# A change to a kernel

A Trainium2 kernel in raw Bass. Each change is traced through the code before it is run; then its result is given, and at the end why.

## The inputs

From the reference program:

~~~python
kernel_name = 'mk_gnn_ffn_d2_gnn_r8_5fb8da'
~~~

The reference program's inputs, by name, type and shape:

~~~text
x: float32 [6250, 256]
src: int32 [100000]
dst: int32 [100000]
L0_gnn_weight: float32 [256, 256]
L0_gnn_attn_l: float32 [4, 64]
L0_gnn_attn_r: float32 [4, 64]
L0_ffn_router_w1: float32 [256, 128]
L0_ffn_router_b1: float32 [128]
L0_ffn_router_w2: float32 [128, 6]
L0_ffn_router_b2: float32 [6]
L0_ffn_expert_w1: float32 [6, 256, 256]
L0_ffn_expert_b1: float32 [6, 256]
L0_ffn_expert_w2: float32 [6, 256, 256]
L0_ffn_expert_b2: float32 [6, 256]
L0_ffn_expert_w3: float32 [6, 256, 256]
L0_ffn_expert_b3: float32 [6, 256]
L1_gnn_W: float32 [256, 256]
L1_gnn_att_src: float32 [4, 64]
L1_gnn_att_dst: float32 [4, 64]
L1_gnn_bias: float32 [256]
L1_ffn_Wg: float32 [256, 8]
L1_ffn_bg: float32 [8]
L1_ffn_W1: float32 [8, 256, 1024]
L1_ffn_b1: float32 [8, 1024]
L1_ffn_W2: float32 [8, 1024, 256]
L1_ffn_b2: float32 [8, 256]
~~~

## The kernel

This version passes the check below. Parts that the changes do not touch are left out, as marked.

~~~python
import concourse.bass as bass
from concourse import mybir
from contextlib import ExitStack
F32 = mybir.dt.float32
I32 = mybir.dt.int32
F32R = mybir.dt.float32r
BF16 = mybir.dt.bfloat16
ALU = mybir.AluOpType
ACT = mybir.ActivationFunctionType
AX = mybir.AxisListType
P = 128
NODES, DIM = 6250, 256
# ... lines 13 to 21 left out
MT = 256
SUB = MT // P
# ... lines 24 to 34 left out
OFFS = (0, 6 * P, 12 * P)
# ... lines 36 to 46 left out
def lift(eng, sems):
    for s in sems:
        eng.sem_inc(s, 1)
def freed(eng, sem, n):
    eng.wait_ge(sem, n + 1)
# ... lines 52 to 62 left out
def gnn_moe(nc, out, x, src, dst, L0_gnn_weight, L0_gnn_attn_l, L0_gnn_attn_r, L0_ffn_router_w1, L0_ffn_router_b1, L0_ffn_router_w2, L0_ffn_router_b2, L0_ffn_expert_w1, L0_ffn_expert_b1, L0_ffn_expert_w2, L0_ffn_expert_b2, L0_ffn_expert_w3, L0_ffn_expert_b3, L1_gnn_W, L1_gnn_att_src, L1_gnn_att_dst, L1_gnn_bias, L1_ffn_Wg, L1_ffn_bg, L1_ffn_W1, L1_ffn_b1, L1_ffn_W2, L1_ffn_b2):
    with ExitStack() as whole:
        K = Shared()
        K.nc = nc
        def tools(stack, tag):
            def sb(name, shape, dt=F32):
                return stack.enter_context(nc.sbuf_tensor(f"{tag}_{name}", shape, dt))
            def pb(name, shape, dt=F32):
                return stack.enter_context(nc.psum_tensor(f"{tag}_{name}", shape, dt))
# ... lines 72 to 75 left out
            def sem(name, software=False):
                if software:
                    return whole.enter_context(nc.semaphore(f"{tag}_{name}"))
# ... lines 79 to 82 left out
            return sb, pb, sem
# ... lines 84 to 89 left out
        sb, pb, sem = tools(whole, "g")
# ... lines 91 to 124 left out
        K.rawL = sb("raw_last", [P, (H1 // P) * DIM])
# ... lines 126 to 131 left out
        project(K, "a0", "load", x=x, gat_weights=(L0_gnn_weight, L0_gnn_attn_r, L0_gnn_attn_l))
# ... lines 133 to 138 left out
def setup(K, src, dst):
    nc = K.nc
    with ExitStack() as stack:
        sb, pb, sem = K.tools(stack, "s")
# ... lines 143 to 221 left out
class EdgeRanges:
# ... lines 223 to 228 left out
        self.last = sb("last", [TILES, 1])
# ... lines 230 to 239 left out
    def load(self, gp):
        K = self.K
        gp.dma_start(self.lo[:, :], K.GR[0:1, :].rearrange("o g -> (o g)").partition_broadcast(TILES)).then_inc(self.ranges_in, 16)
        gp.dma_start(self.hi[:, :], K.GR[1:2, :].rearrange("o g -> (o g)").partition_broadcast(TILES)).then_inc(self.ranges_in, 16)
        K.nc.gpsimd.iota(self.idx[:, :], pattern=[[1, NGRAN]], base=0, channel_multiplier=0,
                         allow_small_or_imprecise_dtypes=True).then_inc(self.index_made, 1)
# ... lines 246 to 252 left out
    def spans(self, v):
        nc, K = self.K.nc, self.K
        lo, hi, idx, first, last, span, cnt, cmp = self.lo, self.hi, self.idx, self.first, self.last, self.span, self.cnt, self.cmp
# ... lines 256 to 268 left out
        ch.link(nc.vector.tensor_scalar(cnt[:, :], cnt[:, :], span[:, 0:1], 1.0, ALU.subtract, ALU.max))
# ... lines 270 to 273 left out
    def table(self, v):
# ... lines 275 to 281 left out
        ch.mark(nc.vector.tensor_tensor(K.ET[0:1, :, 2], inc[0:1, :], row[0:1, :, 1], ALU.subtract))
def project(K, tag, pre, x=None, gat_weights=None, router=None, gate=None):
    nc = K.nc
    with ExitStack() as stack:
        sb, pb, sem = K.tools(stack, tag)
        routed = not gat_weights
        if pre == "load":
            edges = EdgeRanges(K, sb, sem)
            x_in = sem("x_in", software=True)
        NC = DIM + 8 if gat_weights else (E0 if router else E1)
# ... lines 292 to 302 left out
        else:
            bias = sb("bias", [P, NC])
            E = NC
# ... lines 306 to 309 left out
            pad = sb("pad", [P, 2, SUB, wide])
# ... lines 311 to 318 left out
            before = sb("before", [P, E], BF16)
# ... lines 320 to 325 left out
            pr = pb("pr", [P, 512])
        if router:
# ... lines 328 to 330 left out
            pR = [pb(f"pR{n}", [P, 512]) for n in range(2)]
# ... lines 332 to 340 left out
        pT = [pb(f"pT{n}", [P, 512]) for n in range(2)]
        pO = [pb(f"pO{n}", [P, 512]) for n in range(2)]
# ... lines 343 to 361 left out
        o_ready = sem("o_ready")
# ... lines 363 to 380 left out
        lifts = (rows_used, o_ready, pT_ready, y_kept, pO_ready, yT_ready, rh_ready, og_free)
        if routed:
# ... lines 383 to 391 left out
            half = sb("half", [P, 1])
# ... lines 393 to 395 left out
        def tables(ch):
# ... lines 397 to 400 left out
            if router:
                V.tensor_tensor(WT[:, :, 1:2], WT[:, :, 1:2], WT[:, :, 0:1], ALU.subtract).then_inc(exp_in, 1)
# ... lines 403 to 417 left out
            ch.mark(V.tensor_reduce(half[:, :], c2[:, 1:NT], AX.X, ALU.add))
            ch.mark(V.tensor_reduce(final[:, :], ended[:, :], AX.X, ALU.add))
            ch.link(V.tensor_reduce(te[:, :, 0:1], cj[:, :, :], AX.X, ALU.add))
            ch.mark(V.tensor_copy(K.LAST[:, :], half[:, :]))
# ... lines 422 to 443 left out
        def tiles(t, n):
            return slice(t, t + n) if isinstance(t, int) else bass.ds(t, n)
        with nc.Block() as block:
            @block.sync
            def _(sp):
# ... lines 449 to 454 left out
                elif router:
# ... lines 456 to 459 left out
                    sp.dma_start(bias[:, :], b2.partition_broadcast(P)).then_inc(w_in, 16)
                else:
                    wg, bg = gate
                    sp.dma_start(w[:, :, :], wg.rearrange("(k p) n -> p k n", p=P)).then_inc(w_in, 16)
                    sp.dma_start(bias[:, :], bg.partition_broadcast(P)).then_inc(w_in, 16)
                if gate:
                    K.weights["e1"].load_biases(sp)
                if pre == "load":
                    K.weights["e0"].load_biases(sp)
                if routed:
                    if gate:
                        with sp.Fori(0, TRIPS - 1) as i:
                            r0 = sp.snap(i * (BODY * P))
                            freed(sp, y_kept, i * BODY + BODY)
                            sp.sem_inc(passed, 1)
                            sp.dma_start(K.out[bass.ds(r0, BODY * P), :].rearrange("(t p) c -> p t c", p=P),
                                         K.X[:, bass.ds(i * BODY, BODY), :]).then_inc(stored, 16)
                            sp.wait_ge(stored, sp.snap(i * 16 + 16))
# ... lines 478 to 486 left out
                    for e, r0 in enumerate([*ends, E * CAP]):
                        at = slice(r0, r0 + MT) if e == E else bass.ds(r0, MT)
                        sp.dma_start(XS[at, :].rearrange("(s p) d -> p s d", p=P), pad[:, e % 2, :, :]).then_inc(padded, 16)
                    sp.wait_ge(padded, 16 * (E + 1))
                def store(i):
                    r0, half = i * (BODY * P), (i % 2) * BODY
                    if not isinstance(i, int):
                        r0, half = sp.snap(r0), sp.snap(half)
                        rows, part = bass.ds(r0, BODY * P), bass.ds(half, BODY)
                    else:
                        rows, part = slice(r0, r0 + BODY * P), slice(half, half + BODY)
                    n_st = (i + 1) * (32 if pre == "load" else 16)
                    if not isinstance(i, int):
                        n_st = sp.snap(n_st)
                    freed(sp, o_ready, i * BODY + BODY)
                    if pre == "load":
# ... lines 503 to 508 left out
                def free(i):
                    sp.wait_ge(o_ready, i * BODY + (BODY + 2) if isinstance(i, int) else sp.snap(i * BODY + (BODY + 2)))
                    sp.sem_inc(og_free, 1)
                if pre == "load":
                    with sp.Fori(0, TRIPS) as i:
                        store(i)
                        with sp.If(i < TRIPS - 1):
# ... lines 516 to 527 left out
            def _(gp):
                lift(gp, lifts)
                if routed:
                    nc.gpsimd.iota(token[:, :], pattern=[[P, TILES]], base=0, channel_multiplier=1,
                                   allow_small_or_imprecise_dtypes=True).then_inc(token_made, 1)
                    nc.gpsimd.iota(pad[:, :, :, TO].rearrange("p e s -> p (e s)"), pattern=[[P, 2 * SUB]], base=2 * NODEROWS if router else NODEROWS,
                                   channel_multiplier=1, allow_small_or_imprecise_dtypes=True).then_inc(pad_made, 1)
                def gather(i):
                    for j in range(BODY):
                        t = i * BODY + j
                        freed(gp, rows_used, max(0, t - BODY + 1))
                        gp.indirect_dma_start(rows[:, j, :], None, K.T0,
                                              bass.IndirectOffsetOnAxis(ap=K.dstI[:, t:t + 1], axis=0)).then_inc(gathered[j], 16)
                        gp.indirect_dma_start(left[:, j, :], None, K.AL,
                                              bass.IndirectOffsetOnAxis(ap=K.srcI[:, t:t + 1], axis=0)).then_inc(gathered[j], 16)
                def scatter(i, k):
# ... lines 544 to 547 left out
                    for t in range(i * BODY, (i + 1) * BODY):
                        gp.indirect_dma_start(XS, bass.IndirectOffsetOnAxis(ap=K.POS[:, t, k:k + 1], axis=0),
                                              Y[:, t, :], None).then_inc(sent[k], 16)
                if pre == "load":
                    def load(i, to, rows):
                        gp.dma_start(to, rows.rearrange("(t p) d -> p t d", p=P)).then_inc(x_in, 16)
                        gp.wait_ge(x_in, i * 16 + 16)
                    load(0, K.X[:, 0:BODY, :], x[0:BODY * P, :])
                    edges.load(gp)
                    with gp.Fori(1, TRIPS - 1) as i:
                        load(i, K.X[:, bass.ds(i * BODY, BODY), :], x[bass.ds(gp.snap(i * (BODY * P)), BODY * P), :])
                    full = (TILES - 1) * P
                    load(TRIPS - 1, K.X[:, (TRIPS - 1) * BODY:TILES - 1, :], x[(TRIPS - 1) * BODY * P:full, :])
# ... lines 561 to 578 left out
            def _(v):
# ... lines 580 to 588 left out
                if routed:
                    for part in (slice(0, TO),) if router else (slice(0, TO), slice(TO + 1, wide)):
# ... lines 591 to 599 left out
                def update(i):
                    t0 = i * BODY
                    per = {None: 0, "load": 0, "attn0": 6 + 2 * BODY, "combine": BODY}[pre] + BODY
                    ch = Chain(v, chain, i * per)
                    if pre == "load":
                        v.wait_ge(x_in, i * 16 + (32 if isinstance(i, int) and i == TRIPS - 1 else 16))
                        v.sem_inc(passed, 1)
                    if pre == "attn0":
# ... lines 608 to 612 left out
                        nc.vector.tensor_tensor(z[:, :, :], z[:, :, :], z1[:, :, :].to_broadcast([P, BODY, 4]),
                                                ALU.subtract).then_inc(z_ready, 1)
# ... lines 615 to 654 left out
                def norm(i):
# ... lines 656 to 662 left out
                    for j in range(BODY):
                        nc.vector.tensor_scalar(yg[:, j, :], K.X[:, tiles(t0 + j, 1), :].rearrange("p o d -> p (o d)"),
                                                mv[:, j, 0:1], rstd[:, j, :], ALU.subtract, ALU.mult).then_inc(y_ready, 1)
                placing = 25 if router else 27
                def place(i):
# ... lines 668 to 671 left out
                    V.tensor_tensor(lg[:, :, :], pO[0][:, 0:BODY * E].rearrange("p (t e) -> p t e", e=E),
                                    bias[:, :].rearrange("p (o e) -> p o e", o=1).to_broadcast([P, BODY, E]), ALU.add).then_inc(o_ready, 1)
                    freed(v, o_ready, i + 1)
# ... lines 675 to 678 left out
                    if router:
                        ch.link(V.tensor_reduce(r[:, :, :], lg[:, :, :], AX.X, ALU.max))
                        V.tensor_tensor(p[:, :, :], lg[:, :, :], r[:, :, :].to_broadcast(te), ALU.subtract).then_inc(exp_in, 1)
# ... lines 682 to 697 left out
                    if gate:
                        V.tensor_tensor(gap[:, :, :], top[:, :, 1:2], top[:, :, 0:1], ALU.subtract).then_inc(gap_in, 1)
# ... lines 700 to 722 left out
                    if router and (not isinstance(i, int) or i > 0):
# ... lines 724 to 729 left out
                def trip(i):
                    if not isinstance(i, int) or i + 1 < TRIPS:
# ... lines 732 to 734 left out
                    if not isinstance(i, int) or i + 2 < TRIPS:
# ... lines 736 to 740 left out
                if pre == "load":
# ... lines 742 to 751 left out
                if pre == "load":
# ... lines 753 to 758 left out
            def _(act):
                def deviations(i):
# ... lines 761 to 764 left out
                    nc.scalar.activation(std[:, :, :], mv[:, :, 1:2], ACT.Sqrt, bias=K.eps[:, 0:1]).then_inc(std_ready, 1)
# ... lines 766 to 769 left out
                with act.Fori(0, TRIPS) as i:
                    t0 = i * BODY
                    half = act.snap((i % 2) * BODY) if gat_weights else None
                    def take(j):
                        if gat_weights:
                            if j == 0:
                                with act.If(i > 1):
# ... lines 777 to 779 left out
                            if pre != "load":
                                nc.scalar.activation(K.AD[:, bass.ds(t0 + j, 1), :].rearrange("p o d -> p (o d)"),
                                                     pO[j % 2][:, DIM:DIM + 8], ACT.Copy)
                            nc.scalar.activation(og[:, bass.ds(half + j, 1), :].rearrange("p o d -> p (o d)"), pO[j % 2][:, 0:NC], ACT.Copy).then_inc(o_ready, 1)
                    def hidden(j):
                        act.wait_ge(pR_ready, i * BODY + j + 1)
                        nc.scalar.activation(rhT[:, j, :], pR[j % 2][:, 0:P], ACT.Relu, bias=rb1[:, 0:1]).then_inc(rh_ready, 1)
                    freed(act, pO_ready, i if routed else i * BODY)
                    for j in range(BODY):
                        freed(act, pT_ready, i * BODY + j + 1)
                        nc.scalar.activation(yT[:, j, :, :].rearrange("p k m -> p (k m)"), pT[j % 2][:, 0:KC * P],
                                             ACT.Copy).then_inc(yT_ready, 1)
                        if not gat_weights:
                            nc.scalar.activation(Y[:, bass.ds(t0 + j, 1), 0:DIM].rearrange("p o d -> p (o d)"), yg[:, j, :],
                                                 ACT.Copy).then_inc(y_kept, 1)
# ... lines 795 to 799 left out
                        if gate and j == BODY - 3:
                            with act.If(i > 0):
                                shares(i)
                        if j == BODY - 2:
                            with act.If(i < TRIPS - 1):
# ... lines 805 to 817 left out
            def _(pe):
# ... lines 819 to 824 left out
                def outputs(i, j, left, right, n):
                    if gat_weights:
                        freed(pe, o_ready, i * BODY + max(0, j - 1))
                    elif j == 0:
                        freed(pe, o_ready, i)
                    out = pO[j % 2][:, 0:NC] if gat_weights else pO[0][:, j * NC:(j + 1) * NC]
                    for k in range(n):
                        last = nc.tensor.matmul(out, left(k), right(k), start=(k == 0), stop=(k == n - 1))
# ... lines 833 to 856 left out
                def trip(i):
                    for j in range(BODY + 2):
# ... lines 859 to 864 left out
                        if routed and j == 2 and not isinstance(i, int):
# ... lines 866 to 878 left out
class Weights:
    def __init__(self, K, tag, sem, E, H, first, last, middle=None):
        HC = H // P
# ... lines 882 to 887 left out
        self.raw = {"a": K.rawA[:, 0:n].rearrange("p (k h) -> p k h", k=KC),
                    "l": K.rawL[:, 0:HC * DIM].rearrange("p (k d) -> p k d", k=HC)}
        self.bias = {"a": K.BA[:, 0:E * HC], "l": K.BL[:, 0:E, :]}
        if middle:
            self.raw["m"] = K.rawA[:, n:n + HC * H].rearrange("p (k h) -> p k h", k=HC)
            self.bias["m"] = K.BA[:, E * HC:2 * E * HC]
        self.of = {k: (w.rearrange("e k h -> (e k) h"), rows[k]) for k, (w, _) in given.items()}
        self.bias_of = {k: b for k, (_, b) in given.items()}
        self.loaded = {k: sem(f"{tag}_loaded_{k}", software=True) for k in given}
        self.biases = sem(f"{tag}_biases", software=True)
        self.n_biases = len(given)
    def load(self, gp, k, e):
        w, rows = self.of[k]
        if isinstance(e, int):
            at = slice(e * rows, (e + 1) * rows)
        else:
            row = self.nc.s_assert_within(gp.snap(e * rows), 0, w.shape[0] - rows, skip_runtime_bounds_check_because=
                                          "an expert's successor is loaded only where there is one")
            at = bass.ds(row, rows)
        gp.dma_start(self.raw[k], w[at, :].rearrange("(k p) h -> p k h", p=P)).then_inc(self.loaded[k], 16)
    def load_first(self, gp):
        for k in self.of:
            self.load(gp, k, 0)
    def load_biases(self, sp):
        for k, b in self.bias_of.items():
            if k == "l":
                sp.dma_start(self.bias[k], b.partition_broadcast(P)).then_inc(self.biases, 16)
            else:
                sp.dma_start(self.bias[k], b.rearrange("e (c p) -> p (e c)", p=P), allow_slow_non_contiguous=True).then_inc(self.biases, 16)
def experts(K, tag, E, H, func, deep):
    nc = K.nc
# ... lines 919 to 924 stand in the diff
        sb, pb, sem = K.tools(stack, tag)
        def parts(name, shape):
# ... lines 927 to 933 stand in the diff
        to_all = sb("to_all", [P, NT, SUB], I32)
        picked = sb("picked", [P, SUB, 2])
        share = sb("share", [P, NT, SUB])
        scaled = sb("scaled", [P, SUB, DIM])
        to = [sb(f"to{b}", [P, SUB], I32) for b in range(2)]
        xT = [parts(f"xT{b}", [P, KC, MT]) for b in range(2)]
        full = [sb(f"full{n}", [P, MT]) for n in range(4)]
        hT = [parts(f"hT{b}", [P, HC, MT]) for b in range(2)]
        mT = [parts(f"mT{b}", [P, HC, MT]) for b in range(2)] if deep else None
# ... lines 943 to 949 stand in the diff
        x_high = sem("x_high")
        x_in = [sem(f"x_in{b}") for b in range(2)]
        to_ready = sem("to_ready")
        pX_ready = sem("pX_ready")
        xT_ready = sem("xT_ready")
        picked_ready = sem("picked_ready")
        share_ready = sem("share_ready")
        scaled_ready = sem("scaled_ready")
        f_ready, fh_ready, fl_ready = sem("f_ready"), sem("fh_ready"), sem("fl_ready")
        m_ready, mh_ready, ml_ready = sem("m_ready"), sem("mh_ready"), sem("ml_ready")
        tile_done = sem("tile_done")
        o_ready = sem("o_ready")
        sent = [sem(f"sent{s}", software=True) for s in range(SUB)]
        passed = sem("passed")
        ob_free = sem("ob_free")
        def unit_done(eng, sem, g):
            eng.wait_ge(sem, g + 1 + RING)
        def slot_free(eng, sem, g):
            eng.wait_ge(sem, g + 1)
        def field(eng, t, c, top):
            at = slice(t, t + 1) if isinstance(t, int) else bass.ds(t, 1)
            return eng.value_load(K.TE[0:1, at, c:c + 1].rearrange("o a b -> o (a b)"), min_val=0, max_val=top)
        def expert(eng, t):
            return field(eng, t, 0, E - 1)
        def begins(eng, t):
            return eng.If(field(eng, t, 2, 1) > 0)
        def last_pair(eng):
            return eng.value_load(K.LAST[0:1, 0:1], min_val=1, max_val=(NT - 1) // 2 - 1)
        def columns(w, p):
            n = H // NP
            return w[:, :, p * n:(p + 1) * n]
# ... lines 981 to 986 stand in the diff
                lift(gp, (wl_split, ob_free, ob_free))
                def landed(n):
                    for s in range(SUB):
                        gp.wait_ge(sent[s], n * 16)
# ... lines 991 to 997 stand in the diff
                        at = bass.IndirectOffsetOnAxis(ap=to[b][:, s:s + 1], axis=0)
                        if deep:
                            gp.indirect_dma_start(K.YS, at, ob[b][:, s, :], None).then_inc(sent[s], 16)
                        else:
                            gp.indirect_dma_start(K.out, at, ob[b][:, s, :], None, bounds_check=NODES - 1, oob_is_err=False,
                                                  compute_op=ALU.add).then_inc(sent[s], 16)
                def next_first(e):
                    freed(gp, wa_split, (e + 1) * NP)
                    gp.sem_inc(passed, 1)
                    with gp.If(e < E - 1):
                        W.load(gp, "a", e + 1)
                def next_middle(e):
                    freed(gp, wm_split, e + 1)
                    gp.sem_inc(passed, 1)
                    with gp.If(e < E - 1):
                        W.load(gp, "m", e + 1)
                def split_last(e):
# ... lines 1015 to 1023 stand in the diff
                    with gp.If(e < E - 1):
                        W.load(gp, "l", e + 1)
                def trip(i, b):
                    t = i * 2 + b
                    freed(gp, tile_done, t + 1)
# ... lines 1029 to 1039 stand in the diff
                            next_first(expert(gp, t + 2))
                    if b == 0:
                        with gp.If(i > 0):
                            landed(t)
                            gp.sem_inc(ob_free, 1)
                    else:
                        landed(t)
                        gp.sem_inc(ob_free, 1)
                    scatter(t, b)
                split_last(0)
                for w, done, n in (("a", wa_split, NP), ("l", wl_split, NP), ("m", wm_split, 1)):
# ... lines 1051 to 1056 stand in the diff
                last = last_pair(gp)
                with gp.Fori(0, gp.snap(last + 1)) as i:
                    trip(i, 0)
                    trip(i, 1)
                landed(last * 2 + 2)
            @block.sync
            def _(sp):
                def rows(i, b):
                    t = i * 2 + b
                    r0 = field(sp, t, 1, BLANK)
                    if not isinstance(i, int) or i > 0:
                        freed(sp, to_ready, t - 1)
                    sp.dma_start(xs[b][:, :, :], XS[bass.ds(r0, MT), :].rearrange("(s p) d -> p s d", p=P)).then_inc(x_in[b], 16)
                rows(0, 0)
                rows(0, 1)
                last = last_pair(sp)
                with sp.Fori(1, sp.snap(last + 1)) as i:
                    rows(i, 0)
                    rows(i, 1)
                for b in range(D):
                    rows(last + 1, b)
                K.clear_last(sp)
            @block.tensor
            def _(pe):
                def product(out, left, right, start, stop):
                    nc.tensor.matmul(out, left[0], right[0], start=start, stop=False)
                    nc.tensor.matmul(out, left[0], right[1], start=False, stop=False)
                    return nc.tensor.matmul(out, left[1], right[0], start=False, stop=stop)
                def turn(t, q, b):
                    pe.wait_ge(x_in[b], q * 16 + 16)
                    if not isinstance(t, int) or t >= 2:
                        freed(pe, xT_ready, t - 1)
                    for s in range(SUB):
                        for k in range(KC):
                            last = nc.tensor.transpose(pX[b][:, k, s * P:(s + 1) * P], xs[b][:, s, k * P:(k + 1) * P], K.ident[:, :])
                    last.then_inc(pX_ready, 1)
                def first(t, b):
                    e = expert(pe, t)
                    freed(pe, xT_ready, t + 1)
                    for u in range(HC):
                        if u % (HC // NP) == 0:
                            freed(pe, wa_split, e * NP + (u // (HC // NP) + 1))
                        slot_free(pe, fh_ready, t * HC + u)
                        for k in range(KC):
                            last = product(pH[u % RING][:, 0:MT], [w[:, k, u * P:(u + 1) * P] for w in WA],
                                           [x[:, k, :] for x in xT[b]], k == 0, k == KC - 1)
                        last.then_inc(f_ready, 1)
                def middle(t, b):
                    e = expert(pe, t)
                    unit_done(pe, fl_ready, t * HC + (HC - 1))
                    freed(pe, wm_split, e + 1)
                    for u in range(HC):
                        slot_free(pe, mh_ready, t * HC + u)
                        for k in range(HC):
                            last = product(pH[2 + u][:, 0:MT], [w[:, k, u * P:(u + 1) * P] for w in WM],
                                           [h[:, k, :] for h in hT[b]], k == 0, k == HC - 1)
                        last.then_inc(m_ready, 1)
# ... lines 1114 to 1127 stand in the diff
                    if begin:
                        first(r + D, (b + D) % 2)
                    if begin and begin != "last":
                        turn(r + (D + 2), i + (b + D + 2) // 2, (b + D) % 2)
                    if between:
                        middle(r + 1, (b + 1) % 2)
                    if end:
                        final(r, b)
                lift(pe, (pX_ready, f_ready, m_ready, tile_done))
                last = last_pair(pe)
                turn(0, 0, 0)
                turn(1, 0, 1)
                if deep:
                    trip(-1, 0, True, False, False)
                trip(-1, 1, True, deep, False)
                with pe.Fori(0, last) as i:
                    trip(i, 0, True, deep, True)
                    trip(i, 1, True, deep, True)
                trip(last, 0, False if deep else "last", deep, True)
                trip(last, 1, False, False, True)
            @block.scalar
            def _(act):
                def highs(w, t, before, done):
                    e = 0 if isinstance(t, int) and t == 0 else expert(act, t)
                    act.wait_ge(W.loaded[w], e * 16 + 16)
                    raw, to, signal = (rawA, WA[0], wa_high) if w == "a" else (rawM, WM[0], wm_high)
                    if not isinstance(t, int) or t > 0:
                        freed(act, done, t * HC)
                    act.sem_inc(passed, 1)
                    for p in range(NP):
                        nc.scalar.activation(columns(to, p), columns(raw, p), ACT.Copy).then_inc(signal, 1)
                def units(t, b, to, bias, base, ready, h_done, l_done, used):
                    e = expert(act, t)
                    freed(act, *used)
                    for u in range(HC):
                        freed(act, ready, t * HC + (u + 1))
                        slot_free(act, l_done, t * HC + u)
                        at = bias[:, bass.ds(e * HC + u, 1)]
                        n = base + u % RING
                        nc.scalar.activation(full[n][:, :], pH[n][:, 0:MT], func, bias=at)
                        nc.scalar.activation(to[b][0][:, u, :], pH[n][:, 0:MT], func, bias=at).then_inc(h_done, 1)
                def x_highs(t, b):
                    freed(act, pX_ready, t + 1)
# ... lines 1171 to 1183 stand in the diff
                    if begin and begin != "last":
                        x_highs(r + (D + 1), (b + D + 1) % 2)
                    if begin:
                        t = r + D
                        used = (tile_done, t - 1) if not deep else (m_ready, (t - 1) * HC)
                        if isinstance(t, int):
                            used = (tile_done, 0)
                        units(t, (b + D) % 2, hT, W.bias["a"], 0, f_ready, fh_ready, fl_ready, used)
                    if begin and begin != "last":
                        with begins(act, r + (D + 1)):
                            highs("a", r + (D + 1), None, f_ready)
                    if between:
                        t = r + 1
                        used = (tile_done, 0) if isinstance(t, int) else (tile_done, t - 1)
                        units(t, (b + 1) % 2, mT, W.bias["m"], 2, m_ready, mh_ready, ml_ready, used)
                    if between and begin:
# ... lines 1200 to 1209 stand in the diff
                    highs("m", 0, None, m_ready)
                x_highs(0, 0)
                last = last_pair(act)
                if deep:
                    trip(-1, 0, True, False, False)
                trip(-1, 1, True, deep, False)
                with act.Fori(0, last) as i:
                    trip(i, 0, True, deep, True)
                    trip(i, 1, True, deep, True)
                trip(last, 0, False if deep else "last", deep, True)
                trip(last, 1, False, False, True)
            @block.vector
            def _(v):
                V = nc.vector
                def x_out(t, b):
                    v.wait_ge(x_high, t + 1)
                    V.tensor_tensor(xT[b][1][:, :, :], pX[b][:, :, :], xT[b][0][:, :, :], ALU.subtract).then_inc(xT_ready, 1)
                def lows(w, t):
                    e = 0 if isinstance(t, int) and t == 0 else expert(v, t)
                    raw, (high, low), high_done, split = (rawA, WA, wa_high, wa_split) if w == "a" else (rawM, WM, wm_high, wm_split)
                    for p in range(NP):
                        v.wait_ge(high_done, e * NP + (p + 1))
                        V.tensor_tensor(columns(low, p), columns(raw, p), columns(high, p), ALU.subtract).then_inc(split, 1)
                def units(t, b, to, base, h_done, l_done):
                    for u in range(HC):
                        unit_done(v, h_done, t * HC + u)
                        V.tensor_tensor(to[b][1][:, u, :], full[base + u % RING][:, :], to[b][0][:, u, :], ALU.subtract).then_inc(l_done, 1)
                def shares(t, b):
                    at = slice(t, t + 1) if isinstance(t, int) else bass.ds(t, 1)
                    freed(v, pX_ready, t + 1)
                    if deep:
                        V.tensor_copy(to_all[:, at, :].rearrange("p o s -> p (o s)"), xs[b][:, :, TO]).then_inc(to_ready, 1)
                        return
                    e = expert(v, t)
                    freed(v, share_ready, t)
                    V.scalar_tensor_tensor(picked[:, :, :], xs[b][:, :, WHICH:WHICH + 2], K.iota[:, bass.ds(e, 1)], xs[b][:, :, SHARE:SHARE + 2],
                                           ALU.is_equal, ALU.mult).then_inc(picked_ready, 1)
                    v.wait_ge(picked_ready, t + 1)
                    V.tensor_reduce(share[:, at, :].rearrange("p o s -> p (o s)").rearrange("p (s o) -> p s o", o=1),
                                    picked[:, :, :], AX.X, ALU.add).then_inc(share_ready, 1)
                    V.tensor_copy(to_all[:, at, :].rearrange("p o s -> p (o s)"), xs[b][:, :, TO]).then_inc(to_ready, 1)
                def o_out(t, b):
                    e = expert(v, t)
                    v.wait_ge(ob_free, t + 1)
                    freed(v, to_ready, t + 1)
                    V.tensor_copy(to[b][:, :], to_all[:, bass.ds(t, 1), :].rearrange("p o s -> p (o s)"))
                    if deep:
# ... lines 1257 to 1266 stand in the diff
                def trip(i, b, begin, between, end):
                    r = i * 2 + b
                    if begin and begin != "last":
                        x_out(r + (D + 1), (b + D + 1) % 2)
                    if begin:
                        units(r + D, (b + D) % 2, hT, 0, fh_ready, fl_ready)
                    if begin and begin != "last":
                        shares(r + (D + 2), (b + D) % 2)
                        with begins(v, r + (D + 1)):
                            lows("a", r + (D + 1))
                    if between:
                        units(r + 1, (b + 1) % 2, mT, 2, mh_ready, ml_ready)
                    if between and begin:
                        with begins(v, r + 2):
# ... lines 1281 to 1287 stand in the diff
                lows("a", 0)
                if deep:
                    lows("m", 0)
                x_out(0, 0)
                shares(0, 0)
                shares(1, 1)
                last = last_pair(v)
                if deep:
                    trip(-1, 0, True, False, False)
                trip(-1, 1, True, deep, False)
                with v.Fori(0, last) as i:
                    trip(i, 0, True, deep, True)
                    trip(i, 1, True, deep, True)
                trip(last, 0, False if deep else "last", deep, True)
                trip(last, 1, False, False, True)
def attention(K, bias_in):
    nc = K.nc
    J = range(len(CHUNKS))
    with ExitStack() as stack:
        sb, pb, sem = K.tools(stack, "at")
        gm = sb("gm", [P, HEADS])
        gt = sb("gt", [P, HEADS])
        adm = sb("adm", [P, TILES, 8])
        exs = sb("exs", [P, TILES, HEADS])
        pm = sem("pm")
# ... lines 1313 to 1315 left out
        with nc.Block() as block:
            @block.vector
            def _(v):
# ... lines 1319 to 1331 left out
                ch.link(V.tensor_tensor(exs[:, :, :], exs[:, :, :], adm[:, :, 4:8], ALU.subtract))
                V.tensor_scalar(exs[:, :, :], exs[:, :, :], 0.0, None, ALU.min).then_inc(self_z, 1)
            @block.gpsimd
            def _(gp):
                gp.wait_ge(gm_ready, 1)
                nc.gpsimd.partition_all_reduce(gt[:, :], gm[:, :], P, bass.bass_isa.ReduceOp.max).then_inc(gm_all, 1)
# ... lines 1338 to 1350 left out
        bias = sb("bias", [P, DIM])
        res = sb("res", [P, DIM])
        rec = sb("rec", [P, HEADS])
        pAd = [pb(f"pAd{j}", [P, 512]) for j in J]
        pAgg = pb("pAgg", [P, 512])
        pIds = pb("pIds", [P, 512])
        TI = pIds[:, 0:P]
        pEx = [pIds[:, P + j * 64:P + (j + 1) * 64] for j in J]
        pTr = [pb(f"pTr{h}", [P, 512]) for h in range(2)]
# ... lines 1360 to 1381 left out
        def tile_steps(eng, t):
            at = slice(t, t + 1) if isinstance(t, int) else bass.ds(t, 1)
            n = eng.value_load(K.ET[0:1, at, 1:2].rearrange("o a b -> o (a b)"), min_val=1, max_val=MAXSTEPS)
            s0 = eng.value_load(K.ET[0:1, at, 2:3].rearrange("o a b -> o (a b)"), min_val=0, max_val=TILES * MAXSTEPS)
            return n, s0
        with nc.Block() as block:
            @block.sync
            def _(sp):
                sp.dma_start(bias[:, :], bias_in.partition_broadcast(P)).then_inc(bias_ld, 16)
                with sp.Fori(0, TILES) as t:
                    n, s0 = tile_steps(sp, t)
                    base = sp.value_load(K.ET[0:1, bass.ds(t, 1), 0:1].rearrange("o a b -> o (a b)"), min_val=0, max_val=EDGES - GRAN)
                    r0 = sp.snap(t * P)
                    freed(sp, own_used, t)
                    sp.dma_start(own[:, :], K.T1[bass.ds(r0, P), :]).then_inc(own_in, 16)
                    with sp.Fori(0, n) as g:
                        s = sp.snap(s0 + g)
                        e0 = nc.s_assert_within(sp.snap(base + g * SE), 0, EDGES, skip_runtime_bounds_check_because=
                                                "a step begins before its tile's last edge, and SE edges of padding follow the last")
                        at = [sp.snap(e0 + OFFS[j]) for j in J]
                        for j in J:
                            ne = CHUNKS[j] * P
                            freed(sp, scored[j], s)
                            sp.dma_start(idx[j][:, :], K.SRCP[bass.ds(at[j], ne)].rearrange("(p c) -> p c", p=P)).then_inc(src_in[j], 16)
                            freed(sp, onehots[j], s)
                            sp.dma_start(dcol[j][:, :], K.DSTP[bass.ds(at[j], ne)].rearrange("(p c) -> p c", p=P)).then_inc(dst_in[j], 16)
                K.clear_last(sp)
            @block.gpsimd
            def _(gp):
                lift(gp, lifts)
                n, s0 = tile_steps(gp, TILES - 1)
                with gp.Fori(0, gp.snap(s0 + n)) as s:
                    for j in J:
# ... lines 1415 to 1417 left out
                        for c in range(CHUNKS[j]):
                            gp.indirect_dma_start(G[j][:, c, :], None, K.T1,
                                                  bass.IndirectOffsetOnAxis(ap=idx[j][:, c:c + 1], axis=0)).then_inc(gathered[j], 16)
            @block.vector
            def _(v):
# ... lines 1423 to 1430 left out
                def scores(ch, s, j):
# ... lines 1432 to 1437 left out
                    ch.link(V.tensor_tensor(Z[j][:, :, :], Z[j][:, :, :], ad[:, :, 4:8], ALU.subtract))
# ... lines 1439 to 1460 left out
                def finalize(ch, t):
# ... lines 1462 to 1466 left out
                    ch.link(V.tensor_tensor(res[:, :], res[:, :], bias[:, :], ALU.add))
                    Xt = K.X[:, bass.ds(t, 1), :].rearrange("p o d -> p (o d)")
                    ch.mark(V.scalar_tensor_tensor(Xt, res[:, :], 0.0, Xt, ALU.max, ALU.add))
                def tile(t, before):
# ... lines 1471 to 1473 left out
                    V.tensor_copy(cur[:, :], adm[:, bass.ds(t, 1), :].rearrange("p o k -> p (o k)")).then_inc(cur_ready, 1)
                    ch.settle()
                    first_group(ch, s0)
                    if not isinstance(t, int):
                        absorb(s0)
                        finalize(ch, t - 1)
                    ex_t = exs[:, bass.ds(t, 1), :].rearrange("p o h -> p (o h)")
# ... lines 1481 to 1487 left out
                    assert ch.n == START + STEP + (0 if isinstance(t, int) else END)
                    with v.If(n > 1):
                        with v.Fori(1, n) as g:
                            s = v.snap(s0 + g)
# ... lines 1492 to 1503 left out
                s = v.snap(s0 + n)
# ... lines 1505 to 1508 left out
            def _(act):
                def keep_turned(s, j):
                    for h, (a, z) in enumerate(((0, 3), (3, CHUNKS[j]))):
                        act.wait_ge(turned, s * (2 * NJ) + (2 * j + h + 1))
                        nc.scalar.activation(OT[j][:, a:z, :].rearrange("n c p -> n (c p)"), pTr[h][:, 0:(z - a) * P],
                                             ACT.Copy).then_inc(ot_ready, 1)
# ... lines 1515 to 1520 left out
                with act.Fori(0, act.snap(s0 + n)) as s:
# ... lines 1522 to 1528 left out
            def _(pe):
# ... lines 1530 to 1548 left out
                with pe.Fori(0, TILES) as t:
# ... lines 1550 to 1552 left out
                    with pe.Fori(0, n) as g:
                        s = pe.snap(s0 + g)
# ... lines 1555 to 1583 left out
~~~

## The check

Each version is built for the chip and then run in the instruction-level simulator with its race detector on. The run must end, and the outputs must be finite and agree with the reference within bounds. A version can fail by a data race, a semaphore race, a deadlock, NaN or inf, wrong values, a read of memory that it has not written, or a refusal by the build. The simulator fills memory that was never written with NaN and refuses most reads of bytes that still belong to an earlier tile.

## Change 1, to the kernel above

~~~diff
--- before.py
+++ after.py
@@ -919,6 +919,7 @@
     HC = H // P
     D = 2 if deep else 1
     RING = 2 if deep else 4
+    AHEAD = SUB if deep else 0
     NP = 1 if deep else 2
     W = K.weights[tag]
     with ExitStack() as stack:
@@ -927,7 +928,8 @@
             return [sb(f"{name}_{part}", shape, F32R) for part in ("high", "low")]
         WA = parts("WA", [P, KC, H])
         WM = parts("WM", [P, HC, H]) if deep else None
-        WL = parts("WL", [P, HC, DIM])
+        NL = 2 if deep else 1
+        WL = parts("WL", [P, NL * HC, DIM])
         rawA, rawM, rawL = W.raw["a"], W.raw.get("m"), W.raw["l"]
         XS = K.XS[tag]
         xs = [sb(f"xs{b}", [P, SUB, WIDE0 if deep else WIDE1]) for b in range(2)]
@@ -943,7 +945,9 @@
         ob = [sb(f"ob{b}", [P, SUB, DIM]) for b in range(2)]
         pX = [pb(f"pX{b}", [P, KC, MT]) for b in range(2)]
         pH = [pb(f"pH{n}", [P, 512]) for n in range(4)]
-        pO = [pb(f"pO{n}", [P, 512]) for n in range(2)]
+        pO = [pb(f"pO{n}", [P, SUB, DIM]) for n in range(2)]
+        def result(b, s):
+            return pO[b][:, s, :] if deep else pO[s][:, 0, :]
         wa_high, wa_split = sem("wa_high"), sem("wa_split")
         wm_high, wm_split = sem("wm_high"), sem("wm_split")
         wl_high, wl_split = sem("wl_high"), sem("wl_split")
@@ -981,6 +985,11 @@
         def blocks(w, p):
             n = HC // NP
             return w[:, p * n:(p + 1) * n, :]
+        def half(w, e):
+            if not deep:
+                return w
+            at = slice(e % 2 * HC, (e % 2 + 1) * HC) if isinstance(e, int) else bass.ds((e % 2) * HC, HC)
+            return w[:, at, :]
         with nc.Block() as block:
             @block.gpsimd
             def _(gp):
@@ -991,7 +1000,7 @@
                     gp.sem_inc(passed, 1)
                 def scatter(t, b):
                     for s in range(SUB):
-                        freed(gp, o_ready, t * SUB + (s + 1))
+                        freed(gp, o_ready, t * SUB + (s + 1 + AHEAD))
                         if not deep and s > 0:
                             gp.wait_ge(sent[s - 1], t * 16 + 16)
                         gp.sem_inc(passed, 1)
@@ -1015,9 +1024,10 @@
                     gp.wait_ge(W.loaded["l"], e * 16 + 16)
                     gp.sem_inc(passed, 1)
                     for p in range(NP):
-                        nc.gpsimd.tensor_copy(blocks(WL[0], p), blocks(rawL, p)).then_inc(wl_high, 1)
+                        high, low = (blocks(half(w, e), p) for w in WL)
+                        nc.gpsimd.tensor_copy(high, blocks(rawL, p)).then_inc(wl_high, 1)
                         gp.wait_ge(wl_high, e * NP + (p + 1))
-                        nc.gpsimd.tensor_tensor(blocks(WL[1], p), blocks(rawL, p), blocks(WL[0], p), ALU.subtract).then_inc(wl_split, 1)
+                        nc.gpsimd.tensor_tensor(low, blocks(rawL, p), high, ALU.subtract).then_inc(wl_split, 1)
                 def next_last(e):
                     freed(gp, wl_split, (e + 1) * NP)
                     gp.sem_inc(passed, 1)
@@ -1029,11 +1039,14 @@
                     gp.sem_inc(passed, 1)
                     with begins(gp, t + 1):
                         e = expert(gp, t + 1)
-                        split_last(e)
-                        next_last(e)
                         if deep:
+                            with gp.If(e < E - 1):
+                                split_last(gp.snap(e + 1))
+                                next_last(gp.snap(e + 1))
                             next_middle(e)
                         else:
+                            split_last(e)
+                            next_last(e)
                             next_first(e)
                     if deep:
                         with begins(gp, t + 2):
@@ -1051,6 +1064,10 @@
                     if w != "m" or deep:
                         gp.wait_ge(done, n + 1)
                         W.load(gp, w, 1)
+                if deep:
+                    split_last(1)
+                    gp.wait_ge(wl_split, 3)
+                    W.load(gp, "l", 2)
                 if deep:
                     with begins(gp, 1):
                         next_first(expert(gp, 1))
@@ -1114,14 +1131,15 @@
                 def final(t, b):
                     e = expert(pe, t)
                     act_in = (mT if deep else hT)[b]
+                    at = [pe.snap((e % 2) * HC + k) for k in range(HC)] if deep else None
                     unit_done(pe, ml_ready if deep else fl_ready, t * HC + (HC - 1))
                     freed(pe, o_ready if deep else scaled_ready, t * SUB)
-                    for k in range(HC):
-                        if k % (HC // NP) == 0:
+                    for n in range(HC * SUB):
+                        k, s = (n % HC, n // HC) if deep else (n // SUB, n % SUB)
+                        if s == 0 and k % (HC // NP) == 0:
                             freed(pe, wl_split, e * NP + (k // (HC // NP) + 1))
-                        for s in range(SUB):
-                            last = product(pO[s][:, 0:DIM], [a[:, k, s * P:(s + 1) * P] for a in act_in],
-                                           [w[:, k, :] for w in WL], k == 0, k == HC - 1)
+                        right = [w[:, bass.ds(at[k], 1), :].rearrange("p o d -> p (o d)") if deep else w[:, k, :] for w in WL]
+                        last = product(result(b, s), [a[:, k, s * P:(s + 1) * P] for a in act_in], right, k == 0, k == HC - 1)
                     last.then_inc(tile_done, 1)
                 def trip(i, b, begin, between, end):
                     r = i * 2 + b
@@ -1171,13 +1189,13 @@
                     if not isinstance(t, int) or t >= 2:
                         freed(act, f_ready, (t - 1) * HC)
                     nc.scalar.activation(xT[b][0][:, :, :], pX[b][:, :, :], ACT.Copy).then_inc(x_high, 1)
-                def scale(t):
+                def scale(t, b):
                     at = slice(t, t + 1) if isinstance(t, int) else bass.ds(t, 1)
                     freed(act, o_ready, t * SUB)
                     freed(act, share_ready, t + 1)
                     freed(act, tile_done, t + 1)
                     for s in range(SUB):
-                        nc.scalar.activation(scaled[:, s, :], pO[s][:, 0:DIM], ACT.Copy,
+                        nc.scalar.activation(scaled[:, s, :], result(b, s), ACT.Copy,
                                              scale=share[:, at, s:s + 1].rearrange("p o s -> p (o s)")).then_inc(scaled_ready, 1)
                 def trip(i, b, begin, between, end):
                     r = i * 2 + b
@@ -1200,10 +1218,10 @@
                         with begins(act, r + 2):
                             highs("m", r + 2, None, m_ready)
                     if end and not deep:
-                        scale(r)
+                        scale(r, b)
                 act.sem_inc(fh_ready, RING)
                 act.sem_inc(mh_ready, RING)
-                lift(act, (scaled_ready,))
+                lift(act, (scaled_ready,) * (1 + SUB))
                 act.wait_ge(W.biases, 16 * W.n_biases)
                 highs("a", 0, None, f_ready)
                 if deep:
@@ -1257,10 +1275,10 @@
                         freed(v, tile_done, t + 1)
                     for s in range(SUB):
                         if deep:
-                            V.tensor_tensor(ob[b][:, s, :], pO[s][:, 0:DIM], W.bias["l"][:, bass.ds(e, 1), :].rearrange("p o d -> p (o d)"),
+                            V.tensor_tensor(ob[b][:, s, :], result(b, s), W.bias["l"][:, bass.ds(e, 1), :].rearrange("p o d -> p (o d)"),
                                             ALU.add).then_inc(o_ready, 1)
                             continue
-                        freed(v, scaled_ready, t * SUB + (s + 1))
+                        freed(v, scaled_ready, t * SUB + (s + 1 + SUB))
                         V.scalar_tensor_tensor(ob[b][:, s, :], W.bias["l"][:, bass.ds(e, 1), :].rearrange("p o d -> p (o d)"),
                                                share[:, bass.ds(t, 1), s:s + 1].rearrange("p o s -> p (o s)"), scaled[:, s, :],
                                                ALU.mult, ALU.add).then_inc(o_ready, 1)
@@ -1281,7 +1299,7 @@
                             lows("m", r + 2)
                     if end:
                         o_out(r, b)
-                lift(v, (wa_split, wm_split, xT_ready, share_ready, to_ready, o_ready))
+                lift(v, (wa_split, wm_split, xT_ready, share_ready, to_ready) + (o_ready,) * (1 + AHEAD))
                 v.sem_inc(fl_ready, RING)
                 v.sem_inc(ml_ready, RING)
                 v.wait_ge(W.biases, 16 * W.n_biases)
~~~

### Trace

1. The hunks in order.
 - `AHEAD = SUB if deep else 0`: 2 deep, 0 otherwise.
 - `WL` becomes `[P, NL * HC, DIM]`, two halves when deep.
 - `pO` becomes two tiles `[P, SUB, DIM]`; `result(b, s)` is `pO[b][:, s, :]` deep and `pO[s][:, 0, :]` otherwise.
 - `half(w, e)` picks a half of `WL` by `e % 2`.
 - `scatter` waits on `o_ready` with `+ AHEAD`.
 - `split_last` writes into `half(w, e)`.
 - The GpSimd trip, when deep, splits `e + 1` instead of `e`; the non-deep branch keeps its calls.
 - The deep prologue adds `split_last(1)`, `wait_ge(wl_split, 3)` and a load of "l" for expert 2.
 - `final` uses `n`, `at[k]` and `result`.
 - `scale` takes `b`; `scaled_ready` is lifted `1 + SUB` times.
 - The vector side reads `result`, waits on `scaled_ready` with `+ SUB`, and lifts `o_ready` `1 + AHEAD` times.

2. PSUM shapes. `pX` is 2 tiles of 2 x 256 fp32, so 2 banks. `pH` is 4 banks. `pO` is 2 tiles of 2 x 256 fp32 = 2048 bytes, so 2 banks. The sum is 8, as before. Each matmul output is 256 columns and stays inside one bank.

3. Does the second group of deep `final` damage the first, which now shares its bank? `middle` indexes `pH[2 + u]` over four tiles, so deep `HC` is at most 2, and `K.rawA` views fit 2. With HC = 2, n = 0..3 gives (k,s) = (0,0),(1,0),(0,1),(1,1). The s = 0 group is complete before the start flag of s = 1 arrives. The Trainium skill's PSUM page says that flag clears bits and leaves data. The s = 0 sums survive, and nothing adds to them later.

4. Deep `o_ready` counts. The base is 3. `freed(pe, o_ready, t * SUB)` is a wait for 2t+1, hence 2t-2 real increments: `o_out` through tile t-2. For t = 0 and 1 none are needed; t = 2 needs tile 0, which used `pO[0]`, the bank about to be overwritten. Tile t-1 sits in the other bank. `scatter` waits for 2t + s + 4, hence 2t + s + 1 real increments, which is exactly `ob[b][:, s, :]` written. The vector still waits `freed(v, tile_done, t + 1)`. These agree.

5. Deep `WL` halves. Prologue: split 0 into half 0, then `wl_split` reaches 2 (base 1) and "l" 1 is loaded. `split_last(1)` waits for loaded 32, writes half 1, and `wl_split` reaches 3. Only then does "l" 2 overwrite `rawL`. `wl_high` waits are 1 and 2, each after its own copy, before GpSimd reads `high`. At trip t, with tile t+1 beginning expert e = 1: split of 2 writes half 0. The preceding `freed(gp, tile_done, t + 1)` needs t+1 finals done, so expert 0's readers have finished. `next_last(2)` waits for `wl_split >= 4`, which is base 1 plus splits 0, 1, 2, and then loads 3. For e = E-1 the If skips both. PE waits `wl_split >= e + 2`, i.e. e+1 splits. The half it reads was filled by split e. This closes.

6. Operands: GpSimd copies and subtracts only SBUF tiles. `WL` stays F32R through `bass.ds` views. The deep growth is 2 parts x 2 x 256 x 4 = 4096 bytes per partition; the total cannot be formed, since allocations are left out. `at[k]` ranges over 0..3, inside `NL * HC` = 4.

7. Non-deep `scaled_ready`. ACT lifts it 3 times. Vector waits 2t + s + 1 + 2 + 1 = 2t + s + 4, so 2t + s + 1 real increments: `scaled[:, s, :]` is written before it is read. That consumer was adjusted by the extra lift. PE was not: `freed(pe, o_ready if deep else scaled_ready, t * SUB)` waits for 2t+1, now 2t-2 real increments, so scaling only through tile t-2. Before, base 1 required 2t, through tile t-1.

8. Is that a legal slack? Non-deep `result(b, s)` ignores b: tile t-1 and tile t both use `pO[0][:, 0, :]` and `pO[1][:, 0, :]`. With t = 1: PE needs 3, met by the lifts alone, while `scale(0, 0)` has to read those banks. The question is whether another wait puts `scale(t - 1)` before `final(t)`.

9. Other waits in the steady loop. PE trip t runs `first(t + 1)` before `final(t)`. Its `slot_free(pe, fh_ready, (t + 1) * HC + u)` needs (t+1)HC + u - 3 real increments. At u = HC-1 that is (t+1)HC + HC - 4. If HC is above 4 it includes an ACT unit of tile t+1, issued after `scale(t - 1)` on that FIFO engine. If HC is 4 or less it does not. H1 stands in an omitted line, so the steady loop may or may not be covered.

10. The final pair does not depend on HC. PE runs `trip(last, 0, "last", ...)`: `first(2last+1)`, then `final(2last)`. Next comes `trip(last, 1, False, False, True)`: `final(2last+1)` alone. With last = 3, t = 7: waits are `fl_ready` for tile 7's units, `scaled_ready >= 15` (12 real, tiles 0..5), and `wl_split` for its expert. On vector, `units(7)` precedes `o_out(6)`; on ACT, `units(7)` precedes `scale(6)`. So `fl_ready` says nothing about `scale(6)`.

11. Does `wl_split` help? A split on GpSimd follows `tile_done`, not `scaled_ready`; GpSimd's `scatter` of an earlier tile waits on `o_ready`, but `scatter(6)` comes after the trip's splits. It orders nothing about `scale(6)` either. `scale(6)` itself waits `tile_done` for tile 6, so ACT starts reading `pO[0]` and `pO[1]` just when PE is free to overwrite `pO[0]`. The skill's PSUM page makes a TensorE write beside a ScalarE read of one bank and quadrant a collision.

12. Ranking. The deep expert stage runs its new buffering consistently. The non-deep stage lets PE overwrite single-buffered banks with no ordering against ACT's read. Wrong values could follow, but the unordered pair should be reported first. Forecast: the race detector flags `final(t)` against `scale(t - 1)` on `pO`, at the latest on the closing pair of tiles.

Verdict before the run: it fails with a data race (chance of passing: 4 in 100).

### Result

The version failed with a data race.

~~~text
PsumBankConflict: PSUM bank conflict (core 0): Activation READ(e1_pO0) and the earlier PE WRITE(e1_pO0) both use PSUM bank 6, partitions 0-31, and nothing orders them: the earlier instruction is PE instruction #10944 and engine Activation is only synchronized with PE instructions through #10941.
Prior Instruction I-9711 :  PE Matmult out=[dt.float32@e1_pO0_set:[[512, 128], [1, 256]]] in=[dt.float32r@e1_WL_high_set:[[2048, 128], [1, 256]], dt.float32r@e1_hT1_low_set:[[2048, 128], [1, 128]]] start_tensor_calc=False stop_tensor_calc=False tile_size=(128, 128) tile_position=(0, 0) 
Current Instruction I-10422 : ACT Activation out=[dt.float32@e1_scaled_set:[[512, 128], [1, 256]]] in=[dt.float32@e1_pO0_set:[[512, 128], [1, 256]], 0, dt.float32@e1_share_set:R[Activation_tmp_10420][[116, 128], [1, 1]], 0] func=ActivationFunctionType.Copy  update:S[phase0_14]++1
~~~

## Trying a fix

Steps 7 and 10 found this. The Activation READ of e1_pO0 is `scale(2last)`; PE instruction #10944, reading e1_hT1_low, fits `final(2last + 1)`, and #10941 its predecessor's end. Three lifts of `scaled_ready` leave PE's unadjusted wait SUB short; moving that wait keeps the new lifts.

~~~diff
--- before.py
+++ after.py
@@ -1134,5 +1134,5 @@
                     at = [pe.snap((e % 2) * HC + k) for k in range(HC)] if deep else None
                     unit_done(pe, ml_ready if deep else fl_ready, t * HC + (HC - 1))
-                    freed(pe, o_ready if deep else scaled_ready, t * SUB)
+                    freed(pe, o_ready if deep else scaled_ready, t * SUB + (SUB - AHEAD))
                     for n in range(HC * SUB):
                         k, s = (n % HC, n // HC) if deep else (n // SUB, n % SUB)
~~~

Non-deep PE now waits for 2t + 3, which is three lifts plus 2t real increments, so `scale(t - 1)` has finished. At t = 0 the lifts suffice, and `scale(t - 1)` needs only earlier finals, so no deadlock arises. Deep adds zero and keeps its slack. No space is added. The remaining risk is wrong values from the deep halves, since the outputs were not yet compared; steps 4 and 5 make that unlikely. Chance of passing: 92 in 100.

The patched version passed the check.

The run confirms that the restored wait passes the check; the patched version was not run on a chip. The patch cures the fault and keeps every part of the change; deep adds 0. It gives up only an overlap that the non-deep banks cannot hold. The lifts with the vector wait could be mended instead. The message names no tile number. Its operand `e1_hT1_low` makes the writing tile an odd one, and that the tile read is `2last` is inferred from the counts of steps 9 and 10. "needs only earlier finals" is false: `scale` also waits for `o_ready` and `share_ready`.

## Why change 1 failed

The deciding rule, in the message and the Trainium skill's PSUM page, is that a TensorE write and a ScalarE read of one bank and quadrant must be ordered. Before the change, PE's own wait on `scaled_ready`, with one lift beneath it, supplied that order on every tile, the closing pair included. By that page a chip could be harmed too, where the two accesses overlap (not run).

The trace in hindsight. Steps 7, 8 and 10 decided it, and they hold. Step 9 left `HC` open because its line is left out. The message settles it as 8, since its row step of 2048 is `HC` times 256; by step 9's count that covers the steady loop and leaves the closing pair. Step 6 could not form the space total; the build went through. The patched version also shows that the deep halves and the `AHEAD` counts of steps 4 and 5 pass the check. Step 12 named no second fault, and none showed.

To carry over. When a semaphore's base count is lifted, recount every wait on it on every engine, the producer's buffer-free wait as well as the consumer's, and check the drain trips, where an incidental wait of the steady loop may be missing.
